# The containers that hold the on-chip tensors and the semaphores of the cross-attention kernel

A Trainium2 kernel in raw Bass, reviewed for correctness before it was run.

## The reference

~~~python
import numpy as np
import jax
import jax.numpy as jnp
def _softmax(x, axis=-1):
    return jax.nn.softmax(x, axis=axis)
def _gelu(x):
    return jax.nn.gelu(x, approximate=True)
def _silu(x):
    return jax.nn.silu(x)
def _sigmoid(x):
    return jax.nn.sigmoid(x)
def _layernorm(x, axis=-1, eps=1e-05):
    m = jnp.mean(x, axis=axis, keepdims=True)
    v = jnp.var(x, axis=axis, keepdims=True)
    return (x - m) / jnp.sqrt(v + eps)
def _scatter_add(tgt, idx, src, axis=0):
    return tgt.at[idx].add(src)
def _segment_sum(src, seg, n):
    return jax.ops.segment_sum(src, seg, n)
kernel_name = 'mk_xattn_seq_d1_seqx_r4_54599c'
def setup_inputs(seed: int=0):
    np.random.seed(seed)
    _w = jnp.asarray
    def _rec_inputs():
        import jax
        import jax.numpy as jnp
        _rk = jax.random.key(seed)
        x = -0.0001548 + 1 * jax.random.normal(jax.random.fold_in(_rk, 1), (32, 128, 320), jnp.float32)
        _lenS = 128 - jax.random.randint(jax.random.fold_in(_rk, 7), (32,), 0, max(1, 128 // 4) + 1, jnp.int32)
        _lenS2 = 128 - jax.random.randint(jax.random.fold_in(_rk, 8), (32,), 0, max(1, 128 // 4) + 1, jnp.int32)
        _ctx_768P = jax.random.normal(jax.random.fold_in(_rk, 11), (32, 16, 192), jnp.float32)
        _ctx_768c = jax.random.dirichlet(jax.random.fold_in(_rk, 511), 0.3 * jnp.ones((16,), jnp.float32), (32, 128))
        _ctx_768t = jnp.einsum('bsk,bkd->bsd', _ctx_768c, _ctx_768P)
        _ctx_768t = _ctx_768t * jax.lax.rsqrt(jnp.mean(jnp.square(_ctx_768t)) + 1e-12) * 0.953939
        ctx_768 = 0.00141353 + 0.998943 * (_ctx_768t + 0.3 * jax.random.normal(jax.random.fold_in(_rk, 611), (32, 128, 192), jnp.float32))
        return (x, ctx_768)
    x, ctx_768 = _rec_inputs()
    def _L0_xattn_setup():
        import jax, jax.numpy as jnp
        import numpy as np
        HEADS = 8
        NUM_TOKENS = 4
        CROSS_ATTENTION_DIM = 192
        def _mha(q, k, v, heads=HEADS):
            B, Sq, H = q.shape
            Sk = k.shape[1]
            d = H // heads
            qh = q.reshape(B, Sq, heads, d).transpose(0, 2, 1, 3)
            kh = k.reshape(B, Sk, heads, d).transpose(0, 2, 1, 3)
            vh = v.reshape(B, Sk, heads, d).transpose(0, 2, 1, 3)
            scores = jnp.einsum('bhqd,bhkd->bhqk', qh, kh) * jnp.asarray(d, q.dtype) ** (-0.5)
            probs = jax.nn.softmax(scores, axis=-1)
            out = jnp.einsum('bhqk,bhkd->bhqd', probs, vh)
            return out.transpose(0, 2, 1, 3).reshape(B, Sq, H)
        key = jax.random.key(seed)
        ks = jax.random.split(key, 10)
        B, S, H, CAD, T = (4, 256, 320, CROSS_ATTENTION_DIM, NUM_TOKENS)
        sc = 0.02
        return {'hidden_states': jax.random.normal(ks[0], (B, S, H), jnp.float32), 'encoder_hidden_states': jax.random.normal(ks[1], (B, 77 + T, CAD), jnp.float32), 'Wq': jax.random.normal(ks[2], (H, H), jnp.float32) * sc, 'Wk': jax.random.normal(ks[3], (CAD, H), jnp.float32) * sc, 'Wv': jax.random.normal(ks[4], (CAD, H), jnp.float32) * sc, 'Wq_ca': jax.random.normal(ks[5], (T, H), jnp.float32) * sc, 'Wk_ca': jax.random.normal(ks[6], (CAD, H), jnp.float32) * sc, 'Wv_ca': jax.random.normal(ks[7], (CAD, H), jnp.float32) * sc, 'Wout': jax.random.normal(ks[8], (H, H), jnp.float32) * sc, 'b_out': jnp.zeros((H,), jnp.float32)}
    _L0_xattn_all = _L0_xattn_setup()
    _L0_xattn_in = {k: v for k, v in _L0_xattn_all.items() if k in ('Wq', 'Wk', 'Wv', 'Wq_ca', 'Wk_ca', 'Wv_ca', 'Wout', 'b_out')}
    del _L0_xattn_all
    return {'x': x, 'ctx_768': ctx_768, 'L0_xattn_Wq': _L0_xattn_in['Wq'], 'L0_xattn_Wk': _L0_xattn_in['Wk'], 'L0_xattn_Wv': _L0_xattn_in['Wv'], 'L0_xattn_Wq_ca': _L0_xattn_in['Wq_ca'], 'L0_xattn_Wk_ca': _L0_xattn_in['Wk_ca'], 'L0_xattn_Wv_ca': _L0_xattn_in['Wv_ca'], 'L0_xattn_Wout': _L0_xattn_in['Wout'], 'L0_xattn_b_out': _L0_xattn_in['b_out']}
def reference(x, ctx_768, L0_xattn_Wq, L0_xattn_Wk, L0_xattn_Wv, L0_xattn_Wq_ca, L0_xattn_Wk_ca, L0_xattn_Wv_ca, L0_xattn_Wout, L0_xattn_b_out):
    import jax
    import jax.numpy as jnp
    def _L0_xattn_ref(hidden_states, encoder_hidden_states, Wq, Wk, Wv, Wq_ca, Wk_ca, Wv_ca, Wout, b_out):
        import jax, jax.numpy as jnp
        import numpy as np
        HEADS = 8
        NUM_TOKENS = 4
        CROSS_ATTENTION_DIM = 192
        def _mha(q, k, v, heads=HEADS):
            B, Sq, H = q.shape
            Sk = k.shape[1]
            d = H // heads
            qh = q.reshape(B, Sq, heads, d).transpose(0, 2, 1, 3)
            kh = k.reshape(B, Sk, heads, d).transpose(0, 2, 1, 3)
            vh = v.reshape(B, Sk, heads, d).transpose(0, 2, 1, 3)
            scores = jnp.einsum('bhqd,bhkd->bhqk', qh, kh) * jnp.asarray(d, q.dtype) ** (-0.5)
            probs = jax.nn.softmax(scores, axis=-1)
            out = jnp.einsum('bhqk,bhkd->bhqd', probs, vh)
            return out.transpose(0, 2, 1, 3).reshape(B, Sq, H)
        residual = hidden_states
        unet_size = residual.shape[1]
        end_pos = encoder_hidden_states.shape[1] - NUM_TOKENS
        enc = encoder_hidden_states[:, :end_pos, :]
        ca = encoder_hidden_states[:, end_pos:, :]
        query = hidden_states @ Wq
        keyt = enc @ Wk
        valt = enc @ Wv
        hs = _mha(query, keyt, valt)
        ca_q1 = jnp.einsum('btc,th->bch', ca, Wq_ca)
        indices = np.linspace(0, CROSS_ATTENTION_DIM - 1, unet_size).astype(np.int64)
        ca_q1 = ca_q1[:, indices, :]
        ca_hs1 = _mha(ca_q1, residual, residual)
        ca_q2 = ca_hs1 @ Wq
        ca_k2 = ca @ Wk_ca
        ca_v2 = ca @ Wv_ca
        ca_hs2 = _mha(ca_q2, ca_k2, ca_v2)
        out = hs + ca_hs2
        out = out @ Wout + b_out
        out = out + residual
        return out
    x = _L0_xattn_ref(x, ctx_768, L0_xattn_Wq, L0_xattn_Wk, L0_xattn_Wv, L0_xattn_Wq_ca, L0_xattn_Wk_ca, L0_xattn_Wv_ca, L0_xattn_Wout, L0_xattn_b_out)
    return x
_drawn_inputs = setup_inputs
def setup_inputs(seed=0):
    import zlib
    import numpy as np
    out = dict(_drawn_inputs(seed))
    spreads = {'L0_xattn_b_out': (0.0, 0.1)}
    factors = {'L0_xattn_Wq': 8.0, 'L0_xattn_Wk': 8.0, 'L0_xattn_Wq_ca': 35.682, 'L0_xattn_Wk_ca': 8.0}
    for name, (base, spread) in spreads.items():
        noise = np.random.default_rng([zlib.crc32(name.encode()), seed]).standard_normal(out[name].shape)
        drawn = base * np.exp(spread * noise) if base else spread * noise
        out[name] = jnp.asarray(drawn.astype(out[name].dtype))
    for name, factor in factors.items():
        out[name] = (out[name] * factor).astype(out[name].dtype)
    return out
~~~

## The kernel before

This version passed the check below.

~~~python
import concourse.bass as bass
from concourse import mybir
from contextlib import ExitStack
B, S, H, CAD, T, HEADS = 32, 128, 320, 192, 4, 8
D = H // HEADS
SE = S - T
NC = 4
SLOT = 64
NM = 6
XR, NX = 120, 3
X_AT = (0, XR, H - XR)
CR, NK = 96, 2
SCALE = float(D) ** -0.5
UNITS = 4
def tensors(nc, ctx):
    f32, bf16 = mybir.dt.float32, mybir.dt.bfloat16
    class M:
        pass
    m = M()
    def sb(name, shape, dt=f32):
        return ctx.enter_context(nc.sbuf_tensor(name, shape, dt))
    m.wq = sb("wq", [XR, NX, NC, 128])
    m.wqs = sb("wqs", [XR, NX, NC, 128])
    m.wk = sb("wk", [CR, NK, NC, 128])
    m.wv = sb("wv", [CR, NK, H])
    m.wkca = sb("wkca", [CR, NK, NC, 128])
    m.wvca = sb("wvca", [CR, NK, H])
    m.wout = sb("wout", [XR, NX, H])
    m.bias = sb("bias", [128, H])
    m.signs = sb("signs", [128, 4])
    m.ident = sb("ident", [128, 128])
    m.ca_raw = sb("ca_raw", [128, B, CAD])
    m.ca_nat = sb("ca_nat", [128, CAD])
    m.caT = sb("caT", [CR, NK, 128])
    m.wqT = sb("wqT", [128, NX, NC, XR])
    m.k2T = sb("k2T", [128, NC, 128])
    m.g = sb("g", [XR, NX, B, HEADS * T])
    m.v2 = sb("v2", [128, H])
    m.v2blk = sb("v2blk", [HEADS * T, B, H])
    m.x = sb("x", [128, 2, H])
    m.c = sb("c", [128, 2, CAD])
    m.xe = sb("xe", [128, 2, HEADS, D + 1])
    m.xb = sb("xb", [128, 2, H])
    m.xT = sb("xT", [XR, NX, 128])
    m.cT = sb("cT", [CR, NK, 128])
    m.kT = sb("kT", [128, NC, SE])
    m.qT = sb("qT", [128, NC, 128])
    m.v = sb("v", [SE, 2, HEADS, D + 1])
    m.m_hi = sb("m_hi", [128, NC, 128], bf16)
    m.m_res = sb("m_res", [128, NC, 128])
    m.m_mid = sb("m_mid", [128, NC, 128], bf16)
    m.m_st = sb("m_st", [128, NC, 128], bf16)
    m.c_gath = sb("c_gath", [128, 128])
    m.zero = sb("zero", [128, 1])
    m.c_hi = sb("c_hi", [128, 128], bf16)
    m.c_tmp = sb("c_tmp", [128, 128])
    m.c_res = sb("c_res", [128, 128])
    m.c_mid = sb("c_mid", [128, 128], bf16)
    m.c_tmp2 = sb("c_tmp2", [128, 128])
    m.c_st = sb("c_st", [128, 2, 128], bf16)
    m.smax = sb("smax", [128, 2, NC])
    m.shift = sb("shift", [128, 2, NC, 128])
    m.p = sb("p", [128, NC, 128])
    m.rec = sb("rec", [128, 2, NC])
    m.hs = sb("hs", [128, 2, H])
    m.ca = sb("ca", [128, H])
    m.aT = sb("aT", [XR, NX, 128])
    m.max3 = sb("max3", [128, HEADS])
    m.sh3 = sb("sh3", [128, HEADS * T])
    m.p3 = sb("p3", [128, HEADS * T])
    m.sum3 = sb("sum3", [128, HEADS])
    m.rec3 = sb("rec3", [128, HEADS])
    m.p3n = sb("p3n", [128, HEADS * T])
    m.p3T = sb("p3T", [HEADS * T, 128])
    m.osum = sb("osum", [128, H])
    m.oT = sb("oT", [XR, NX, 128])
    m.y = sb("y", [128, 2, H])
    def bank(name):
        return ctx.enter_context(nc.psum_tensor(name, [128, 512], f32))
    m.s_bank = [bank("s_bank0"), bank("s_bank1")]
    m.st_bank = bank("st_bank")
    m.pv_bank = bank("pv_bank")
    m.ring = [bank(f"ring{r}") for r in range(4)]
    return m
SEMAPHORES = """
x_loaded0 x_loaded1 c_loaded0 c_loaded1 wq_loaded wk_loaded wv_loaded wout_loaded small_loaded ca_loaded
ca_nat_loaded wca_loaded ident_zeroed ident_made zero_made ca_zeroed v2_zeroed v2_placed ones_v ones_x wq_scaled ca_fixed
setup_made setup_copied
xT_made cT_made kT_made v_made qT_made s_made st_made pv_made aT_made s3_made p3T_made o3_made oT_made y_made
xT_copied cT_copied kT_copied v_copied qT_copied m_hi_made m_res_made m_mid_made m_stacked
c_step c_stacked xe_copied xb_made
maxed shifted exped reced normed aT_copied
max3_made sh3_made p3_made sum3_made rec3_made p3n_made p3T_copied o_summed oT_copied y_added stored0 stored1
""".split()
def semaphores(nc, ctx):
    class N:
        pass
    n = N()
    for name in SEMAPHORES:
        n.__dict__[name] = ctx.enter_context(nc.semaphore(name))
    return n
def wait(eng, sem, count):
    if not isinstance(count, int) or count > 0:
        eng.wait_ge(sem, count)
def run_batches(eng, step):
    step(0, -1, True, False, False)
    step(0, 0, True, True, False)
    step(0, 1, True, True, True)
    with eng.Fori(1, B // 2 - 1) as i:
        step(i, 0, True, True, True)
        step(i, 1, True, True, True)
    last = B // 2 - 1
    step(last, 0, True, True, True)
    step(last, 1, False, True, True)
    step(last, 2, False, False, True)
def xattn_kernel(nc, x, c, wq_pad, wk_pad, wkca_pad, wv, wvca, wout, bias, signs, out):
    ACT, ALU, AX = mybir.ActivationFunctionType, mybir.AluOpType, mybir.AxisListType
    ctx = ExitStack()
    with ctx:
        m = tensors(nc, ctx)
        s = semaphores(nc, ctx)
        x_loaded, c_loaded = (s.x_loaded0, s.x_loaded1), (s.c_loaded0, s.c_loaded1)
        stored = (s.stored0, s.stored1)
        block = ctx.enter_context(nc.Block())
        def heads_of(t, slot):
            return t.rearrange("p (c j d) -> p c j d", c=NC, j=2)[:, :, slot, :]
        @block.sync
        def _(sp):
            def load(i, u):
                sp.dma_start(m.x[:, u % 2, :], x[bass.ds(2 * i + u, 1)].rearrange("b s h -> (b s) h")
                             ).then_inc(x_loaded[u % 2], 16)
                sp.dma_start(m.c[:, u % 2, :], c[bass.ds(2 * i + u, 1)].rearrange("b s h -> (b s) h")
                             ).then_inc(c_loaded[u % 2], 16)
            load(0, 0)
            sp.dma_start(m.wk[:, :, :, :], wk_pad).then_inc(s.wk_loaded, 16)
            sp.dma_start(m.wv[:, :, :], wv).then_inc(s.wv_loaded, 16)
            load(0, 1)
            sp.dma_start(m.bias[:, :], bias).then_inc(s.small_loaded, 16)
            sp.dma_start(m.ca_nat[:, :], c[:, SE:S, :]).then_inc(s.ca_nat_loaded, 16)
            sp.dma_start(m.wkca[:, :, :, :], wkca_pad).then_inc(s.wca_loaded, 16)
            sp.dma_start(m.wvca[:, :, :], wvca).then_inc(s.wca_loaded, 16)
            sp.dma_start(m.wout[:, :, :], wout).then_inc(s.wout_loaded, 16)
            sp.wait_ge(s.v2_zeroed, 1)
            sp.wait_ge(s.setup_copied, 2)
            for h in range(HEADS):
                for t in range(T):
                    sp.dma_start(m.v2blk[h * T + t:h * T + t + 1, :, h * D:(h + 1) * D],
                                 m.v2[t:128:T, h * D:(h + 1) * D]).then_inc(s.v2_placed, 16)
            def step(i, u, ahead, attend, ending):
                b = 2 * i + u
                if attend and ahead and not (isinstance(i, int) and b + 2 >= B):
                    sp.wait_ge(s.xT_made, b + 1)
                    sp.wait_ge(s.xb_made, b + 1)
                    sp.wait_ge(s.cT_made, b + 1)
                    load(i, u + 2)
                if ending:
                    sp.wait_ge(s.y_added, b)
                    sp.dma_start(out[bass.ds(b - 1, 1)].rearrange("b s h -> (b s) h"),
                                 m.y[:, (u - 1) % 2, :]).then_inc(stored[(u - 1) % 2], 16)
            run_batches(sp, step)
            sp.wait_ge(s.stored0, 16 * (B // 2))
            sp.wait_ge(s.stored1, 16 * (B // 2))
        @block.gpsimd
        def _(pool):
            g = nc.gpsimd
            g.memset(m.ident[:, :], 0.0).then_inc(s.ident_zeroed, 1)
            pool.wait_ge(s.ident_zeroed, 1)
            g.affine_select(out=m.ident[:, :], in_=m.ident[:, :], compare_op=ALU.not_equal, fill=1.0,
                            base=0, pattern=[[-1, 128]], channel_multiplier=1).then_inc(s.ident_made, 1)
            g.memset(m.zero[:, :], 0.0).then_inc(s.zero_made, 1)
            g.memset(m.v[:, :, :, D:D + 1], 1.0).then_inc(s.ones_v, 1)
            g.memset(m.xe[:, :, :, D:D + 1], 1.0).then_inc(s.ones_x, 1)
            g.memset(m.v2blk[:, :, :], 0.0).then_inc(s.v2_zeroed, 1)
            pool.wait_ge(s.ca_loaded, 2 * NM * 16)
            g.tensor_copy(m.ca_raw[:, :, CAD - 2:CAD - 1], m.ca_raw[:, :, CAD - 1:CAD]).then_inc(s.ca_fixed, 1)
            pool.wait_ge(s.ca_fixed, 1)
            pool.wait_ge(s.small_loaded, 32)
            pool.wait_ge(s.zero_made, 1)
            def pairs(t):
                return t.rearrange("p (n r) -> p n r", r=2)
            def column(t, n):
                return t.to_broadcast([128, n])
            def step(i, u, ahead, attend, ending):
                b = 2 * i + u
                if not ahead:
                    return
                nxt = (u + 1) % 2
                rows = m.ca_raw[:, bass.ds(b + 1, 1), :].rearrange("p b (n r) -> p (b n) r", r=3)[:, :, 0:2]
                g.tensor_copy(pairs(m.c_gath[:, :]), rows).then_inc(s.c_step, 1)
                pool.wait_ge(s.c_step, 6 * (b + 1) + 1)
                g.tensor_tensor(m.c_hi[:, :], m.c_gath[:, :], column(m.zero[:, :], S), ALU.add
                                ).then_inc(s.c_step, 1)
                pool.wait_ge(s.c_step, 6 * (b + 1) + 2)
                g.tensor_tensor(m.c_tmp[:, :], m.c_hi[:, :], column(m.signs[:, 2:3], S), ALU.mult
                                ).then_inc(s.c_step, 1)
                pool.wait_ge(s.c_step, 6 * (b + 1) + 3)
                g.tensor_tensor(m.c_res[:, :], m.c_gath[:, :], m.c_tmp[:, :], ALU.add).then_inc(s.c_step, 1)
                pool.wait_ge(s.c_step, 6 * (b + 1) + 4)
                g.tensor_tensor(m.c_mid[:, :], m.c_res[:, :], column(m.zero[:, :], S), ALU.add
                                ).then_inc(s.c_step, 1)
                pool.wait_ge(s.c_step, 6 * (b + 1) + 5)
                g.tensor_tensor(m.c_tmp2[:, :], m.c_mid[:, :], column(m.signs[:, 3:4], S), ALU.mult
                                ).then_inc(s.c_step, 1)
                pool.wait_ge(s.c_step, 6 * (b + 1) + 6)
                wait(pool, s.s_made, UNITS * b)
                g.tensor_tensor(m.c_st[:, nxt, :], m.c_res[:, :], m.c_tmp2[:, :], ALU.add
                                ).then_inc(s.c_stacked, 1)
                xn = m.x[:, nxt, :]
                pool.wait_ge(x_loaded[nxt], 16 * (i + (u + 1) // 2 + 1))
                wait(pool, s.pv_made, UNITS * b)
                g.tensor_tensor(m.xe[:, nxt, :, 0:D], xn.rearrange("p (h d) -> p h d", h=HEADS),
                                m.zero[:, :].unsqueeze(2).to_broadcast([128, HEADS, D]), ALU.add
                                ).then_inc(s.xe_copied, 1)
                wait(pool, s.y_added, b)
                g.tensor_tensor(m.xb[:, nxt, :], xn, m.bias[:, :], ALU.add).then_inc(s.xb_made, 1)
            run_batches(pool, step)
        @block.tensor
        def _(pe):
            mm = nc.tensor.matmul
            def three_transposes(dst, src):
                for k in range(NX):
                    last = nc.tensor.transpose(dst[0:XR, k * 128:(k + 1) * 128],
                                               src[:, X_AT[k]:X_AT[k] + XR], m.ident[:, :])
                return last
            def project_padded(dst, w, act, n_rows, n, chunks):
                for ch in chunks:
                    for k in range(n_rows):
                        last = mm(dst[:, ch * 128:ch * 128 + n], w[:, k, ch, :], act[:, k, 0:n],
                                  start=(k == 0), stop=(k == n_rows - 1))
                return last
            def scores(i, u, unit):
                b, slot = 2 * i + u, unit % 2
                at = slice(SLOT * slot, SLOT * slot + (D if unit < 2 else SLOT))
                if unit == 0:
                    pe.wait_ge(s.kT_copied, b + 1)
                    pe.wait_ge(s.qT_copied, b + 1)
                if unit == 2:
                    pe.wait_ge(s.m_stacked, b + 1)
                    pe.wait_ge(s.c_stacked, b + 1)
                wait(pe, s.shifted, UNITS * b + unit - 1)
                n = SE if unit < 2 else S
                for ch in range(NC):
                    dst = m.s_bank[unit % 2][:, ch * n:(ch + 1) * n]
                    if unit < 2:
                        last = mm(dst, m.qT[at, ch, :], m.kT[at, ch, :], start=True, stop=True)
                    else:
                        last = mm(dst, m.c_st[at, u % 2, :], m.m_st[at, ch, :], start=True, stop=True)
                last.then_inc(s.s_made, 1)
            def transpose_scores(i, u, unit):
                b = 2 * i + u
                n = SE if unit < 2 else S
                pe.wait_ge(s.shifted, UNITS * b + unit + 1)
                wait(pe, s.exped, UNITS * b + unit)
                for ch in range(NC):
                    last = nc.tensor.transpose(m.st_bank[0:n, ch * 128:(ch + 1) * 128],
                                               m.shift[:, unit % 2, ch, 0:n], m.ident[:, :])
                last.then_inc(s.st_made, 1)
            def apply_probs(i, u, unit):
                b, slot = 2 * i + u, unit % 2
                if unit == 0:
                    pe.wait_ge(s.v_copied, b + 1)
                if unit == 2:
                    pe.wait_ge(s.xe_copied, b + 1)
                pe.wait_ge(s.exped, UNITS * b + unit + 1)
                wait(pe, s.normed, UNITS * b + unit)
                for ch in range(NC):
                    dst = m.pv_bank[:, ch * (D + 1):(ch + 1) * (D + 1)]
                    if unit < 2:
                        last = mm(dst, m.p[0:SE, ch, :], m.v[:, u % 2, 2 * ch + slot, :], start=True, stop=True)
                    else:
                        last = mm(dst, m.p[:, ch, :], m.xe[:, u % 2, 2 * ch + slot, :], start=True, stop=True)
                last.then_inc(s.pv_made, 1)
            def setup():
                def item(n):
                    if n >= 4:
                        pe.wait_ge(s.setup_copied, n - 3)
                    return m.ring[n % 4]
                pe.wait_ge(s.v_copied, 2)
                pe.wait_ge(s.kT_copied, 2)
                pe.wait_ge(s.m_hi_made, 2)
                pe.wait_ge(s.m_res_made, 2)
                pe.wait_ge(s.ca_nat_loaded, 16)
                r = item(0)
                for k in range(NK):
                    last = nc.tensor.transpose(r[0:CR, k * 128:(k + 1) * 128],
                                               m.ca_nat[:, k * CR:(k + 1) * CR], m.ident[:, :])
                last.then_inc(s.setup_made, 1)
                r = item(1)
                pe.wait_ge(s.wca_loaded, 32)
                pe.wait_ge(s.setup_copied, 1)
                for k in range(NK):
                    last = mm(r[:, 0:H], m.caT[:, k, :], m.wvca[:, k, :], start=(k == 0), stop=(k == NK - 1))
                last.then_inc(s.setup_made, 1)
                r = item(2)
                project_padded(r, m.wkca, m.caT, NK, 128, range(NC)).then_inc(s.setup_made, 1)
                for k in range(NX):
                    r = item(3 + k)
                    for ch in range(NC):
                        last = nc.tensor.transpose(r[:, ch * XR:(ch + 1) * XR], m.wqs[:, k, ch, :],
                                                   m.ident[0:XR, 0:XR])
                    last.then_inc(s.setup_made, 1)
                pe.wait_ge(s.setup_copied, 6)
                for k in range(NX):
                    for slot in range(2):
                        r = item(6 + 2 * k + slot)
                        at = slice(SLOT * slot, SLOT * slot + D)
                        for ch in range(NC):
                            last = mm(r[0:XR, ch * 128:(ch + 1) * 128], m.wqT[at, k, ch, :], m.k2T[at, ch, :],
                                      start=True, stop=True)
                        last.then_inc(s.setup_made, 1)
                pe.wait_ge(s.setup_copied, 12)
                pe.wait_ge(s.v2_placed, 16 * HEADS * T)
            def step(i, u, ahead, attend, ending):
                b, nxt = 2 * i + u, (u + 1) % 2
                r = m.ring
                if attend:
                    scores(i, u, 1)
                if ahead:
                    pe.wait_ge(x_loaded[nxt], 16 * (i + (u + 1) // 2 + 1))
                    three_transposes(r[0], m.x[:, nxt, :]).then_inc(s.xT_made, 1)
                    pe.wait_ge(c_loaded[nxt], 16 * (i + (u + 1) // 2 + 1))
                    wait(pe, s.v_copied, b + 1)
                    for k in range(NK):
                        last = nc.tensor.transpose(r[1][0:CR, k * 128:(k + 1) * 128],
                                                   m.c[:, nxt, k * CR:(k + 1) * CR], m.ident[:, :])
                    last.then_inc(s.cT_made, 1)
                if attend:
                    transpose_scores(i, u, 0)
                if ending:
                    pe.wait_ge(s.normed, UNITS * b)
                    wait(pe, s.y_added, b - 1)
                    three_transposes(r[2], m.ca[:, :]).then_inc(s.aT_made, 1)
                if ahead:
                    pe.wait_ge(s.cT_copied, b + 2)
                    project_padded(r[3], m.wk, m.cT, NK, SE, range(0, 2))
                if attend:
                    apply_probs(i, u, 0)
                    scores(i, u, 2)
                if ahead:
                    project_padded(r[3], m.wk, m.cT, NK, SE, range(2, 4)).then_inc(s.kT_made, 1)
                if attend:
                    transpose_scores(i, u, 1)
                if ahead:
                    for k in range(NK):
                        last = mm(r[1][0:SE, 0:H], m.cT[:, k, 0:SE], m.wv[:, k, :], start=(k == 0), stop=(k == NK - 1))
                    last.then_inc(s.v_made, 1)
                if attend:
                    apply_probs(i, u, 1)
                    scores(i, u, 3)
                if ending:
                    pe.wait_ge(s.aT_copied, b)
                    if ahead:
                        pe.wait_ge(s.xT_copied, b + 2)
                    for k in range(NX):
                        last = mm(r[0][:, 0:HEADS * T], m.aT[:, k, :],
                                  m.g[:, k, bass.ds(b - 1, 1), :].rearrange("p b n -> p (b n)"),
                                  start=(k == 0), stop=(k == NX - 1))
                    last.then_inc(s.s3_made, 1)
                if ahead:
                    pe.wait_ge(s.xT_copied, b + 2)
                    project_padded(r[2], m.wqs, m.xT, NX, 128, range(0, 2))
                if attend:
                    transpose_scores(i, u, 2)
                if ahead:
                    project_padded(r[2], m.wqs, m.xT, NX, 128, range(2, 4)).then_inc(s.qT_made, 1)
                if ending:
                    pe.wait_ge(s.p3n_made, b)
                    if ahead:
                        pe.wait_ge(s.kT_copied, b + 2)
                    nc.tensor.transpose(r[3][0:HEADS * T, 0:128], m.p3n[:, :], m.ident[:, :]).then_inc(s.p3T_made, 1)
                if attend:
                    apply_probs(i, u, 2)
                if ending:
                    pe.wait_ge(s.p3T_copied, b)
                    mm(r[0][:, 0:H], m.p3T[:, :], m.v2blk[:, bass.ds(b - 1, 1), :].rearrange("p b n -> p (b n)"),
                       start=True, stop=True).then_inc(s.o3_made, 1)
                if ahead:
                    scores(i, u + 1, 0)
                if ending:
                    pe.wait_ge(s.o_summed, b)
                    if ahead:
                        pe.wait_ge(s.v_copied, b + 2)
                    three_transposes(r[1], m.osum[:, :]).then_inc(s.oT_made, 1)
                if attend:
                    transpose_scores(i, u, 3)
                if ending:
                    pe.wait_ge(s.oT_copied, b)
                    if ahead:
                        pe.wait_ge(s.m_res_made, b + 2)
                        pe.wait_ge(s.m_hi_made, b + 2)
                    for k in range(NX):
                        last = mm(r[2][:, 0:H], m.oT[:, k, :], m.wout[:, k, :], start=(k == 0), stop=(k == NX - 1))
                    last.then_inc(s.y_made, 1)
                if attend:
                    apply_probs(i, u, 3)
                if isinstance(i, int) and b == 0:
                    setup()
            pe.wait_ge(s.ident_made, 1)
            pe.wait_ge(s.wk_loaded, 16)
            pe.wait_ge(s.wq_scaled, 1)
            pe.wait_ge(s.wv_loaded, 16)
            pe.wait_ge(s.wout_loaded, 16)
            pe.wait_ge(s.ones_v, 1)
            pe.wait_ge(s.ones_x, 1)
            run_batches(pe, step)
        @block.scalar
        def _(act):
            act.dma_start(m.wq[:, :, :, :], wq_pad).then_inc(s.wq_loaded, 16)
            act.dma_start(m.signs[:, :], signs).then_inc(s.small_loaded, 16)
            act.wait_ge(s.ca_zeroed, 1)
            for slot in range(2):
                for pair in range(NM):
                    at = SLOT * slot + D + T * pair
                    act.dma_start(m.ca_raw[at:at + T, :, :], c[:, SE:S, :].rearrange("b t n -> t b n")
                                  ).then_inc(s.ca_loaded, 16)
            def copy(dst, src, sem):
                nc.scalar.activation(dst, src, ACT.Copy).then_inc(sem, 1)
            def by_blocks(bank, rows, n, width=128):
                return bank[0:rows, 0:n * width].rearrange("p (k q) -> p k q", k=n)
            def exps(i, u, unit):
                b = 2 * i + u
                n = SE if unit < 2 else S
                act.wait_ge(s.st_made, UNITS * b + unit + 1)
                wait(act, s.pv_made, UNITS * b + unit)
                nc.scalar.activation(m.p[0:n, :, :], by_blocks(m.st_bank, n, NC), ACT.Exp).then_inc(s.exped, 1)
            def setup():
                act.wait_ge(s.setup_made, 1)
                copy(m.caT[:, :, :], by_blocks(m.ring[0], CR, NK), s.setup_copied)
                act.wait_ge(s.setup_made, 2)
                copy(m.v2[:, :], m.ring[1][:, 0:H], s.setup_copied)
                act.wait_ge(s.setup_made, 3)
                copy(m.k2T[:, :, :], by_blocks(m.ring[2], 128, NC), s.setup_copied)
                for k in range(NX):
                    act.wait_ge(s.setup_made, 4 + k)
                    copy(m.wqT[:, k, :, :], by_blocks(m.ring[(3 + k) % 4], 128, NC, XR), s.setup_copied)
                for k in range(NX):
                    for slot in range(2):
                        n = 6 + 2 * k + slot
                        act.wait_ge(s.setup_made, n + 1)
                        dst = m.g[:, k, :, :].rearrange("p b (c j t) -> p c b j t", c=NC, j=2)[:, :, :, slot, :]
                        src = m.ring[n % 4][0:XR, :].rearrange("p (c b t) -> p c b t", c=NC, b=B)
                        copy(dst, src, s.setup_copied)
            def step(i, u, ahead, attend, ending):
                b, nxt, r = 2 * i + u, (u + 1) % 2, m.ring
                if ahead:
                    act.wait_ge(s.xT_made, b + 2)
                    copy(m.xT[:, :, :], by_blocks(r[0], XR, NX), s.xT_copied)
                    act.wait_ge(s.cT_made, b + 2)
                    copy(m.cT[:, :, :], by_blocks(r[1], CR, NK), s.cT_copied)
                if attend:
                    exps(i, u, 0)
                if ending:
                    act.wait_ge(s.aT_made, b)
                    copy(m.aT[:, :, :], by_blocks(r[2], XR, NX), s.aT_copied)
                if ahead:
                    act.wait_ge(s.kT_made, b + 2)
                    copy(m.kT[:, :, :], by_blocks(r[3], 128, NC)[:, :, 0:SE], s.kT_copied)
                if attend:
                    exps(i, u, 1)
                if ending:
                    act.wait_ge(s.sh3_made, b)
                    nc.scalar.activation(m.p3[:, :], m.sh3[:, :], ACT.Exp).then_inc(s.p3_made, 1)
                if attend:
                    exps(i, u, 2)
                if ahead:
                    act.wait_ge(s.qT_made, b + 2)
                    copy(m.qT[:, :, :], by_blocks(r[2], 128, NC), s.qT_copied)
                    copy(m.m_hi[:, :, :], by_blocks(r[2], 128, NC), s.m_hi_made)
                if ending:
                    act.wait_ge(s.oT_made, b)
                    copy(m.oT[:, :, :], by_blocks(r[1], XR, NX), s.oT_copied)
                if attend:
                    exps(i, u, 3)
                if ahead:
                    act.wait_ge(s.m_res_made, b + 2)
                    copy(m.m_mid[:, :, :], m.m_res[:, :, :], s.m_mid_made)
                if isinstance(i, int) and b == 0:
                    setup()
            run_batches(act, step)
        @block.vector
        def _(dve):
            v = nc.vector
            v.memset(m.ca_raw[:, :, :], 0.0).then_inc(s.ca_zeroed, 1)
            dve.wait_ge(s.wq_loaded, 16)
            v.tensor_scalar(m.wqs[:, :, :, :], m.wq[:, :, :, :], SCALE, None, ALU.mult).then_inc(s.wq_scaled, 1)
            dve.wait_ge(s.small_loaded, 32)
            def over(t, n):
                return t.unsqueeze(2).to_broadcast([t.shape[0], t.shape[1], n])
            def shift(i, u, unit):
                n, at = (SE if unit < 2 else S), UNITS * (2 * i + u) + unit
                src = m.s_bank[unit % 2][:, 0:NC * n].rearrange("p (c k) -> p c k", c=NC)
                dve.wait_ge(s.s_made, at + 1)
                v.tensor_reduce(m.smax[:, unit % 2, :], src, AX.X, ALU.max).then_inc(s.maxed, 1)
                dve.wait_ge(s.maxed, at + 1)
                wait(dve, s.st_made, at - 1)
                v.tensor_tensor(m.shift[:, unit % 2, :, 0:n], src, over(m.smax[:, unit % 2, :], n),
                                ALU.subtract).then_inc(s.shifted, 1)
            def normalise(i, u, unit):
                at = UNITS * (2 * i + u) + unit
                src = m.pv_bank[:, 0:NC * (D + 1)].rearrange("p (c d) -> p c d", c=NC)
                dve.wait_ge(s.pv_made, at + 1)
                v.reciprocal(m.rec[:, unit % 2, :], src[:, :, D]).then_inc(s.reced, 1)
                dve.wait_ge(s.reced, at + 1)
                dst = heads_of(m.hs[:, u % 2, :] if unit < 2 else m.ca[:, :], unit % 2)
                v.tensor_tensor(dst, src[:, :, 0:D], over(m.rec[:, unit % 2, :], D), ALU.mult
                                ).then_inc(s.normed, 1)
            def step(i, u, ahead, attend, ending):
                b, nxt, r = 2 * i + u, (u + 1) % 2, m.ring
                by_head = [m.sh3[:, :], m.p3[:, :], m.p3n[:, :], r[0][:, 0:HEADS * T]]
                sh3, p3, p3n, s3 = (t.rearrange("p (h t) -> p h t", h=HEADS) for t in by_head)
                if attend:
                    shift(i, u, 1)
                    normalise(i, u, 0)
                    shift(i, u, 2)
                if ahead:
                    dve.wait_ge(s.v_made, b + 2)
                    v.tensor_copy(m.v[:, nxt, :, 0:D], r[1][0:SE, 0:H].rearrange("p (h d) -> p h d", h=HEADS)
                                  ).then_inc(s.v_copied, 1)
                if attend:
                    normalise(i, u, 1)
                    shift(i, u, 3)
                if ending:
                    dve.wait_ge(s.s3_made, b)
                    v.tensor_reduce(m.max3[:, :], s3, AX.X, ALU.max).then_inc(s.max3_made, 1)
                    dve.wait_ge(s.max3_made, b)
                    v.tensor_tensor(sh3, s3, over(m.max3[:, :], T), ALU.subtract).then_inc(s.sh3_made, 1)
                    dve.wait_ge(s.p3_made, b)
                    v.tensor_reduce(m.sum3[:, :], p3, AX.X, ALU.add).then_inc(s.sum3_made, 1)
                    dve.wait_ge(s.sum3_made, b)
                    v.reciprocal(m.rec3[:, :], m.sum3[:, :]).then_inc(s.rec3_made, 1)
                    dve.wait_ge(s.rec3_made, b)
                    v.tensor_tensor(p3n, p3, over(m.rec3[:, :], T), ALU.mult).then_inc(s.p3n_made, 1)
                    dve.wait_ge(s.p3T_made, b)
                    v.tensor_copy(m.p3T[:, :], r[3][0:HEADS * T, 0:128]).then_inc(s.p3T_copied, 1)
                if attend:
                    normalise(i, u, 2)
                if ending:
                    dve.wait_ge(s.o3_made, b)
                    v.tensor_tensor(m.osum[:, :], r[0][:, 0:H], m.hs[:, (u - 1) % 2, :], ALU.add
                                    ).then_inc(s.o_summed, 1)
                if ahead:
                    dve.wait_ge(s.m_hi_made, b + 2)
                    v.scalar_tensor_tensor(m.m_res[:, :, :], m.m_hi[:, :, :], m.signs[:, 0:1],
                                           r[2][:, :].rearrange("p (c k) -> p c k", c=NC), ALU.mult, ALU.add
                                           ).then_inc(s.m_res_made, 1)
                    shift(i, u + 1, 0)
                if ending:
                    dve.wait_ge(s.y_made, b)
                    dve.wait_ge(s.xb_made, b)
                    wait(dve, stored[(u - 1) % 2], 16 * (i + (u - 1) // 2))
                    v.tensor_tensor(m.y[:, (u - 1) % 2, :], r[2][:, 0:H], m.xb[:, (u - 1) % 2, :], ALU.add
                                    ).then_inc(s.y_added, 1)
                if attend:
                    normalise(i, u, 3)
                if ahead:
                    dve.wait_ge(s.m_mid_made, b + 2)
                    v.scalar_tensor_tensor(m.m_st[:, :, :], m.m_mid[:, :, :], m.signs[:, 1:2], m.m_res[:, :, :],
                                           ALU.mult, ALU.add).then_inc(s.m_stacked, 1)
            run_batches(dve, step)
def kernel(x, ctx_768, L0_xattn_Wq, L0_xattn_Wk, L0_xattn_Wv, L0_xattn_Wq_ca, L0_xattn_Wk_ca, L0_xattn_Wv_ca,
           L0_xattn_Wout, L0_xattn_b_out):
    import numpy as np
    import concourse.bacc as bacc
    from concourse.bass_utils import run_bass_kernel_spmd
    f = np.float32
    wq, wk, wv, wq_ca, wk_ca, wv_ca, wout, bias = (np.asarray(a) for a in (
        L0_xattn_Wq, L0_xattn_Wk, L0_xattn_Wv, L0_xattn_Wq_ca, L0_xattn_Wk_ca, L0_xattn_Wv_ca, L0_xattn_Wout,
        L0_xattn_b_out))
    def padded(w, rows, n):
        out = np.zeros((rows, n, NC, 2, SLOT), f)
        out[..., 0:D] = w.reshape(n, rows, NC, 2, D).transpose(1, 0, 2, 3, 4)
        return out
    def by_threes(w):
        out = np.zeros((NX, XR) + w.shape[1:], f)
        out[0], out[1] = w[0:XR], w[XR:2 * XR]
        out[2, D:] = w[2 * XR:]
        return out
    wq_pad = padded(by_threes(wq).reshape(NX * XR, H), XR, NX)
    for h in range(HEADS):
        k, row = (h // 3, h % 3 * D) if h < 6 else (2, (h - 5) * D)
        for pair in range(NM):
            wq_pad[row:row + D, k, h // 2, h % 2, D + T * pair:D + T * (pair + 1)] = wq_ca[:, h * D:(h + 1) * D].T
    m_part, c_part = (0, 0, 1, 1, 0, 2), (0, 1, 0, 1, 2, 0)
    signs = np.zeros((2, SLOT, 4), f)
    for pair in range(NM):
        for col, part in ((0, m_part), (2, c_part)):
            signs[:, D + T * pair:D + T * (pair + 1), col] = -1.0 if part[pair] >= 1 else 0.0
            signs[:, D + T * pair:D + T * (pair + 1), col + 1] = -1.0 if part[pair] == 2 else 0.0
    def by_halves(w):
        return w.reshape(NK, CR, H).transpose(1, 0, 2)
    arrays = {
        "x": x, "c": ctx_768, "wq_pad": wq_pad.reshape(XR, NX, NC, 128),
        "wk_pad": padded(wk, CR, NK).reshape(CR, NK, NC, 128),
        "wkca_pad": padded(wk_ca, CR, NK).reshape(CR, NK, NC, 128),
        "wv": by_halves(wv), "wvca": by_halves(wv_ca), "wout": by_threes(wout).transpose(1, 0, 2),
        "bias": np.broadcast_to(bias, (128, H)), "signs": signs.reshape(128, 4),
    }
    arrays = {k: np.ascontiguousarray(a) for k, a in arrays.items()}
    nc = bacc.Bacc("TRN2", target_bir_lowering=False, num_devices=1)
    args = [nc.dram_tensor("in_" + k, a.shape, mybir.dt.float32, kind="ExternalInput").ap() for k, a in arrays.items()]
    out = nc.dram_tensor("out", (B, S, H), mybir.dt.float32, kind="ExternalOutput").ap()
    xattn_kernel(nc, *args, out)
    return run_bass_kernel_spmd(nc, [{"in_" + k: a for k, a in arrays.items()}], core_ids=[0]).results[0]["out"]
~~~

## The change

The kernel keeps its SBUF and PSUM tensors in one object, `m`, and its semaphores in another, `s`. This version replaces two empty throwaway classes with `SimpleNamespace`, and builds the semaphore object in a single expression over `SEMAPHORES`. Allocation order, names, shapes and every engine's program are meant to stay as they were.

~~~diff
--- before.py
+++ after.py
@@ -1,7 +1,8 @@
 import concourse.bass as bass
 from concourse import mybir
 from contextlib import ExitStack
+from types import SimpleNamespace
 B, S, H, CAD, T, HEADS = 32, 128, 320, 192, 4, 8
 D = H // HEADS
 SE = S - T
 NC = 4
@@ -13,11 +14,9 @@
 SCALE = float(D) ** -0.5
 UNITS = 4
 def tensors(nc, ctx):
     f32, bf16 = mybir.dt.float32, mybir.dt.bfloat16
-    class M:
-        pass
-    m = M()
+    m = SimpleNamespace()
     def sb(name, shape, dt=f32):
         return ctx.enter_context(nc.sbuf_tensor(name, shape, dt))
     m.wq = sb("wq", [XR, NX, NC, 128])
     m.wqs = sb("wqs", [XR, NX, NC, 128])
@@ -92,14 +91,9 @@
 maxed shifted exped reced normed aT_copied
 max3_made sh3_made p3_made sum3_made rec3_made p3n_made p3T_copied o_summed oT_copied y_added stored0 stored1
 """.split()
 def semaphores(nc, ctx):
-    class N:
-        pass
-    n = N()
-    for name in SEMAPHORES:
-        n.__dict__[name] = ctx.enter_context(nc.semaphore(name))
-    return n
+    return SimpleNamespace(**{name: ctx.enter_context(nc.semaphore(name)) for name in SEMAPHORES})
 def wait(eng, sem, count):
     if not isinstance(count, int) or count > 0:
         eng.wait_ge(sem, count)
 def run_batches(eng, step):
~~~

## The check

The check is the build for the chip, then a run in the instruction-level simulator with its race detector on. The run must end, and the outputs must be finite and agree with the reference within bounds. The ways it can end:

A. it passes
B. a data race: two accesses to the same memory (SBUF, PSUM or DRAM) that nothing orders, a PSUM bank conflict among them
C. a semaphore race: a wait that different increments can meet, or an increment or clear that is not ordered with a wait and can change what the wait sees
D. deadlock or hang: instructions wait on each other for ever, whether the build finds the cycle, the simulator stops, or the run times out
E. NaN or inf turns up in an output or on the way
F. wrong values: finite, but they differ from the reference by more than the check allows
G. a read of memory that was never written or still holds another tile's data, or an access out of bounds
H. the build refuses the kernel: no space, an operand or instruction that the hardware rules do not allow, or a check of the builder such as low-precision accumulation
I. the chip stops the program with an error

## The review, before the run

**What the change touches.** Three places differ: the import, `m = SimpleNamespace()` in `tensors`, and the returned namespace in `semaphores`. No instruction, wait, slice or shape differs from the version that passed. The question is whether the new objects can change what the builder sees.

**Allocation order and lifetime.** The dict comprehension evaluates `ctx.enter_context(nc.semaphore(name))` once per name, in the order of the list, as the loop did. `tensors` still calls `sb` and `bank` in the same sequence, so SBUF offsets and banks are unchanged. All contexts enter the same `ExitStack`, which stays open through `with ctx:`, so nothing is released early. `nc` and `ctx` are parameters of `semaphores`, and the comprehension captures them.

**Names.** A repeated entry in `SEMAPHORES` would allocate twice and keep the later one, both before and after. The list holds 69 distinct names, against the 256 on the core, of which some are reserved. Each is a plain identifier, so `**{...}` accepts it. Lookups such as `s.x_loaded0`, `s.c_step` and `s.stored1` find the attributes the old `n.__dict__[name]` assignments made. `SimpleNamespace` has no attribute that collides with `m.x`, `m.c`, `m.v`, `m.p` or `m.g`.

**Behaviour of the container.** `SimpleNamespace` compares by value and is not hashable, unlike an instance of an empty class. Neither `m` nor `s` is hashed, compared or passed into a builder call; only their attributes are. Assigning `m.s_bank` and `m.ring` as lists works as before.

**Space.** PSUM takes two `s_bank`, one `st_bank`, one `pv_bank` and four `ring` banks: eight of eight, each `[128, 512]` fp32, or 2 KiB per partition. The largest SBUF tensors are `v2blk` (32·320·4 = 40,960 B), `ca_raw` (24,576 B) and `g` (12,288 B). The total stays well below the roughly 208 KiB usable per partition.

**Counts, rechecked because they hang on the semaphore object.**
- `ca_loaded`: 2·6 DMAs of 16 give 192, and the wait is `2 * NM * 16`.
- `v2_placed`: 32 DMAs give 512, and the wait is `16 * HEADS * T`.
- `setup_copied`: 3 + 3 + 6 copies give 12, matching `pe.wait_ge(s.setup_copied, 12)`. Its second increment is the `m.v2` copy, which Sync awaits before placing `v2blk`.
- `stored0` and `stored1`: 16 stores each give 256, matching `16 * (B // 2)`.
- `s_made`, `shifted`, `exped`, `pv_made` and `normed` step by one per unit, four units per batch, matching `UNITS * b + unit + 1`.
- `c_step`: six increments per prefetched batch, waited as `6 * (b + 1) + 1` to `+ 6`, starting at b = -1.

**Reuse in flight.** Loads into `m.x` and `m.c` still wait on `xT_made`, `xb_made` and `cT_made` at `b + 1`. Reuse of the `m.y` halves waits on `stored[(u - 1) % 2]`. The ring-bank handovers keep their waits, for example `pe.wait_ge(s.m_res_made, b + 2)` before the output projection overwrites `r[2]`. The step order in `run_batches` is untouched.

**Uninitialised reads and numerics.** The memsets of `ca_raw`, `v2blk`, `ident` and the ones columns are unchanged and waited on. The hi/mid/residual split in bf16, the softmax shift and the `signs` columns are identical, so the values computed are the same.

**Least trusted place.** It is the `SimpleNamespace(**{...})` expression, because every wait and increment resolves through it. A lost or renamed entry would raise an attribute error while the kernel is built, and none is lost. The remaining risk is whatever the earlier version carried unseen, and that version passed this check.

Chances: A 97%, B 0.6%, C 0.4%, D 0.4%, E 0.1%, F 0.5%, G 0.2%, H 0.7%, I 0.1%.

Forecast: A.

## The result

The version passed the check.

## Which parts matter

Each of these was run through the same check:

- the change without its part at lines 17 to 19 (from `class M:`) of the kernel before: passed the check
- the change without its part at lines 96 to 101 (from `class N:`) of the kernel before: passed the check

## Why

The version before passed, and the change leaves every line below `semaphores` alone. So it holds if the two new objects give the builder the same tensors, semaphores, order and lifetime.

**Semaphores.** `SimpleNamespace(**{name: ctx.enter_context(nc.semaphore(name)) for name in SEMAPHORES})` runs the value expression once for each of the 69 distinct names, in list order, as the old loop did. All 69 fit in the 256 on the core, of which some are reserved. Each name gets its own handle, entered on the same `ExitStack`, which stays open for the whole of `with ctx:`.

Slips that could have mattered (not run):
- One `nc.semaphore` call shared by all names would let waits be met by foreign increments.
- A private stack closed inside the function would end every semaphore's scope before the engine blocks use it.
- A missing import would stop the build at `m = SimpleNamespace()`.

**Tensors.** Only the line that makes `m` differs; the `sb` and `bank` calls follow in the same sequence. The eight banks `s_bank` (2), `st_bank`, `pv_bank` and `ring` (4) fill PSUM as before, with none spare.

**The container type.** A `SimpleNamespace` compares by value and cannot be hashed, unlike an instance of the old empty class. No line hashes or compares `m` or `s`, or hands either to the builder. `wait_ge` and `then_inc` get attributes of `s`, and `ctx.enter_context` gets what `nc` returns.

**Orderings carried over, with numbers.**
- `m.x`: step b loads batch b + 2 into the half that holds batch b. `xT_made` reaches 1 in step -1, which transposes batch 0, so `sp.wait_ge(s.xT_made, b + 1)` means batch b has been transposed. The `xb_made` wait covers Pool's reads in the same way. With `xb_made` waited only to b (not run), the load could overwrite rows that Pool still reads. PE's transposes of batch b are also ordered by Sync's earlier waits, on `setup_copied` at first and then on `y_added`.
- `m.c_st`: step b writes the half last used by batch b - 1. The fourth and last score unit of that batch brings `s_made` to 4b, which is `wait(pool, s.s_made, UNITS * b)`.
- `m.y`: before y of batch b - 1 is written, DVE waits for `16 * (i + (u - 1) // 2)`. At u = 1 that is i earlier stores to half 0, at u = 0 it is i - 1 to half 1, and at the last step (u = 2, i = 15) it is 15 to half 1.
- `ring[2]`: in a step with `ahead` set, the output projection waits for `m_res_made` and `m_hi_made` at b + 2, so the q projection has been read. The next `three_transposes(r[2], ...)` waits for `y_added` at b - 1, counted in its own step, so the previous y has been read.

**What the runs say.** Putting class `M` back alone passes, and so does putting class `N` back alone. With the passing version before the change, all four combinations of the two objects are seen to pass, apart from the import line, which the version before does not have. Neither part repairs or hides a fault of the other.

**Not settled.** The runs report pass only. They do not show that the emitted programs are identical; that is read from the code. Nor do they show how wide the margin to the value bounds is.

## On a chip

A pass in the simulator does not show a run on a chip: the Trainium skill's ScalarE page measures `exp` off by up to 165 ULP on trn2 for inputs in [1,2), and nothing shown says whether the simulator models that error in the three softmaxes. The change itself adds nothing new for the chip, since by the code it alters only Python containers.

## The review in hindsight

The review forecast A, and that is the result. The deciding step was to treat the change as a question of what the builder sees: "The question is whether the new objects can change what the builder sees." It then closed that question by evaluation order, stack lifetime, distinct names and the container's hash and equality behaviour. Naming the last was useful, because it is a real difference between a `SimpleNamespace` and an instance of an empty class.

Its count of 69 semaphores agrees with the list, and its totals for `ca_loaded`, `v2_placed`, `setup_copied` and the two `stored` semaphores agree with the code. The part on buffer reuse is thinner. It quotes the waits on `xT_made` and `stored` without showing why `b + 1` or `16 * (i + (u - 1) // 2)` is the right number. That was not needed here, as those lines are the same as in a version that passed. No real flaw affected the forecast.

## What to carry to other kernels

When a change swaps only the Python object that holds tensors or semaphores, check four things: each allocation runs once per name, in the same order, on the same open context stack, and no code hashes, compares or passes on the object itself. If one of them fails, the waits and buffers have to be argued afresh. If all four hold, the new version still carries whatever faults the old one had. Here putting either old class back alone also passed, which agrees with reading the containers as interchangeable in this kernel.
